# A change to a kernel

A Trainium2 kernel in raw Bass. Each change is traced through the code before it is run; then its result is given, and at the end why.

## The reference

~~~python
import numpy as np
import jax
import jax.numpy as jnp
def _softmax(x, axis=-1):
    return jax.nn.softmax(x, axis=axis)
def _gelu(x):
    return jax.nn.gelu(x, approximate=True)
def _silu(x):
    return jax.nn.silu(x)
def _sigmoid(x):
    return jax.nn.sigmoid(x)
def _layernorm(x, axis=-1, eps=1e-5):
    m = jnp.mean(x, axis=axis, keepdims=True)
    v = jnp.var(x, axis=axis, keepdims=True)
    return (x - m) / jnp.sqrt(v + eps)
def _scatter_add(tgt, idx, src, axis=0):
    return tgt.at[idx].add(src)
def _segment_sum(src, seg, n):
    return jax.ops.segment_sum(src, seg, n)
kernel_name = 'mk_prb_d1_jaxref_1024_081cb2'
def setup_inputs(seed: int = 0):
    np.random.seed(seed)
    _w = jnp.asarray
    def _L0_attn_setup():
        import jax, jax.numpy as jnp
        import numpy as np
        import math
        B, T, C = (2, 2048, 1024)
        H = 16
        D = C // H
        def alibi_slopes(n_heads):
            start = 2.0 ** (-2.0 ** (-(math.log2(n_heads) - 3)))
            return jnp.asarray([start * start ** i for i in range(n_heads)], dtype=jnp.float32)
        key = jax.random.key(seed)
        ks = jax.random.split(key, 6)
        x = jax.random.normal(ks[0], (B, T, C), dtype=jnp.float32)
        W_attn = jax.random.normal(ks[1], (C, 3 * C), dtype=jnp.float32) * 0.02
        b_attn = jnp.zeros((3 * C,), dtype=jnp.float32)
        W_proj = jax.random.normal(ks[2], (C, C), dtype=jnp.float32) * 0.02
        b_proj = jnp.zeros((C,), dtype=jnp.float32)
        temperature = jnp.ones((1,), dtype=jnp.float32) * 2.0
        return {'x': x, 'W_attn': W_attn, 'b_attn': b_attn, 'W_proj': W_proj, 'b_proj': b_proj, 'temperature': temperature}
    _L0_attn_in = _L0_attn_setup()
    def _L0_ffn_setup():
        import jax, jax.numpy as jnp
        import numpy as np
        DIM = 1024
        HIDDEN = 3072
        SCALE = 1.0 / 127.0
        def _dequant(w_int, dtype):
            return w_int.astype(dtype) * jnp.asarray(SCALE, dtype)
        key = jax.random.key(seed)
        k_x, k_g, k_u, k_d = jax.random.split(key, 4)
        x = jax.random.normal(k_x, (4, 2048, DIM), dtype=jnp.float32)
        w_gate = jax.random.randint(k_g, (HIDDEN, DIM), -127, 128, dtype=jnp.int32)
        w_up = jax.random.randint(k_u, (HIDDEN, DIM), -127, 128, dtype=jnp.int32)
        w_down = jax.random.randint(k_d, (DIM, HIDDEN), -127, 128, dtype=jnp.int32)
        return {'x': x, 'w_gate': w_gate, 'w_up': w_up, 'w_down': w_down}
    _L0_ffn_in = _L0_ffn_setup()
    _d = {
        "L0_attn_x": _L0_attn_in["x"],
        "L0_attn_W_attn": _L0_attn_in["W_attn"],
        "L0_attn_b_attn": _L0_attn_in["b_attn"],
        "L0_attn_W_proj": _L0_attn_in["W_proj"],
        "L0_attn_b_proj": _L0_attn_in["b_proj"],
        "L0_attn_temperature": _L0_attn_in["temperature"],
        "L0_ffn_w_gate": _L0_ffn_in["w_gate"],
        "L0_ffn_w_up": _L0_ffn_in["w_up"],
        "L0_ffn_w_down": _L0_ffn_in["w_down"],
    }
    _x0 = _d["L0_attn_x"]
    _d["L0_attn_x"] = jax.random.normal(jax.random.fold_in(jax.random.key(seed), 1), (8, 2048, 1024), dtype=_x0.dtype)
    del _x0
    return _d
def reference(L0_attn_x, L0_attn_W_attn, L0_attn_b_attn, L0_attn_W_proj, L0_attn_b_proj, L0_attn_temperature, L0_ffn_w_gate, L0_ffn_w_up, L0_ffn_w_down):
    def _L0_attn_ref(x, W_attn, b_attn, W_proj, b_proj, temperature):
        import jax, jax.numpy as jnp
        import numpy as np
        import math
        B, T, C = (2, 2048, 1024)
        H = 16
        D = C // H
        def alibi_slopes(n_heads):
            start = 2.0 ** (-2.0 ** (-(math.log2(n_heads) - 3)))
            return jnp.asarray([start * start ** i for i in range(n_heads)], dtype=jnp.float32)
        Bc, Tc, Cc = x.shape
        qkv = x @ W_attn + b_attn
        q, k, v = jnp.split(qkv, 3, axis=-1)
        q = q.reshape(Bc, Tc, H, D)
        k = k.reshape(Bc, Tc, H, D)
        v = v.reshape(Bc, Tc, H, D)
        scale = 1.0 / math.sqrt(D)
        att = jnp.einsum('bqhd,bkhd->bhqk', q, k) * scale
        att = att / temperature
        pos = jnp.arange(Tc, dtype=jnp.float32)
        rel = pos[None, :] - pos[:, None]
        slopes = alibi_slopes(H)
        bias = slopes[:, None, None] * rel[None, :, :]
        causal = pos[None, :] <= pos[:, None]
        bias = jnp.where(causal[None, :, :], bias, -jnp.inf)
        att = att + bias[None, :, :, :]
        w = jax.nn.softmax(att, axis=-1)
        y = jnp.einsum('bhqk,bkhd->bqhd', w, v).reshape(Bc, Tc, Cc)
        return y @ W_proj + b_proj
    def _L0_ffn_ref(x, w_gate, w_up, w_down):
        import jax, jax.numpy as jnp
        import numpy as np
        DIM = 1024
        HIDDEN = 3072
        SCALE = 1.0 / 127.0
        def _dequant(w_int, dtype):
            return w_int.astype(dtype) * jnp.asarray(SCALE, dtype)
        wg = _dequant(w_gate, x.dtype)
        wu = _dequant(w_up, x.dtype)
        wd = _dequant(w_down, x.dtype)
        gate = jnp.einsum('bsd,hd->bsh', x, wg)
        up = jnp.einsum('bsd,hd->bsh', x, wu)
        h = jax.nn.silu(gate) * up
        return jnp.einsum('bsh,dh->bsd', h, wd)
    x = L0_attn_x
    xn = _layernorm(x, axis=-1)
    x = x + _L0_attn_ref(xn, L0_attn_W_attn, L0_attn_b_attn, L0_attn_W_proj, L0_attn_b_proj, L0_attn_temperature) + _L0_ffn_ref(xn, L0_ffn_w_gate, L0_ffn_w_up, L0_ffn_w_down)
    return x
~~~

## The kernel

This version passes the check below. Parts that the changes do not touch are left out, as marked.

~~~python
import contextlib
import math
import numpy as np
import ml_dtypes
import concourse.bass as bass
import concourse.mybir as mybir
from concourse.bass_utils import run_bass_kernel_spmd
from concourse.alu_op_type import AluOpType
F32 = mybir.dt.float32
BF16 = mybir.dt.bfloat16
I32 = mybir.dt.int32
AF = mybir.ActivationFunctionType
AX = mybir.AxisListType
BF = ml_dtypes.bfloat16
C = 1024
H = 16
HID = 3072
DC = C // 128
HCN = HID // 128
HCP = HCN // 2
NHP = H // 2
KS = 67
KT = 98
VW = 65
NPT = 8
LEAD = 22.0
NF_ATT = 88
SEMS = (
    "l_const", "l_x0", "l_x1", "l_x2", "l_x3", "l_bv", "l_wv", "l_wq0", "l_wq1",
    "l_h00", "l_h01", "l_h02", "l_h03", "l_h10", "l_h11", "l_h12", "l_h13",
    "l_gu0", "l_gu1", "s_wd", "l_wd", "l_wp", "s_h0", "s_h1", "s_h2", "s_h3",
    "l_hb0", "l_hb1", "l_xr0", "l_xr1", "s_out0", "s_out1",
    "g_set", "g_th", "g_s",
    "v_t", "v_bp", "v_cbq", "v_ln", "v_xn", "v_q", "v_mx", "v_mc", "v_rc", "v_y", "v_h", "v_out",
    "a_c", "a_sd", "a_xe", "a_v", "a_k", "a_m", "a_e", "a_yt", "a_th", "a_g",
    "p_c", "p_xT", "p_v", "p_qk", "p_s", "p_m", "p_t", "p_av", "p_yt", "p_g", "p_u", "p_d",
)
def score_groups():
    out = []
    for n in range(4 * H):
        b = n % 4
        for i in range(4):
            for c in range(b):
                out.append((n, i, c * 512, 512, c))
            out.append((n, i, b * 512, (i + 1) * 128, b))
    return out
def key_groups():
    out = []
    for n in range(4 * H):
        b = n % 4
        for kt in range(4 * b):
            out.append((n, [(kt, 0, 0, 512)]))
        out.append((n, [(4 * b, 0, 0, 512)]))
        out.append((n, [(4 * b + 1, 1, 0, 384), (4 * b + 3, 3, 384, 128)]))
        out.append((n, [(4 * b + 2, 2, 0, 256)]))
    return out
def attention_plan(sg, tg):
    ls = {g[0]: s for s, g in enumerate(sg)}
    lt = {g[0]: t for t, g in enumerate(tg)}
    ft = {g[0]: t for t, g in reversed(list(enumerate(tg)))}
    sw = [g[3] / 512 for g in sg]
    tw = [sum(x[3] for x in g[1]) / 512 for g in tg]
    steps = []
    s = t = a = 0
    scum = tcum = 0.0
    m_from, m_at, t_at, y_at = {}, {}, {}, {}
    todo_m, todo_y = [], []
    qk, qk_half, misc_free = 0, 0, 0
    av_from = 0
    n_yt = 0
    while n_yt < 4 * NHP:
        k = len(steps)
        S, T, A, M = [], None, [], None
# ... lines 74 to 81 left out
        if t < len(tg) and m_at.get(tg[t][0], k) + 2 <= k:
            T = t
# ... lines 84 to 89 left out
            if ls[sg[s][0]] == s:
                todo_m.append(sg[s][0])
                m_from[sg[s][0]] = (scum + 2.5, k + 3)
            s += 1
        while a < t and len(A) < 2:
            n = tg[a][0]
            if t_at[a] + 2 > k or (ft[n] == a and k < av_from):
                break
            A.append(a)
            if lt[n] == a:
                av_from = k + 3
                if (n // 4) % 2:
                    y_at[n] = k + 3
                    todo_y.append(n)
            a += 1
        if qk_half:
            M = ("qk", qk, 1)
            qk, qk_half = qk + 1, 0
            misc_free = k + 2
        elif k >= misc_free:
            if todo_m and (scum >= m_from[todo_m[0]][0] or s == len(sg)) and k >= m_from[todo_m[0]][1]:
                n = todo_m.pop(0)
                m_at[n] = k
                M = ("m", n, 0)
                misc_free = k + 2
            elif qk < 8 * (NHP - 1) and scum >= 68 * (qk // 8) + 24 + 5 * (qk % 8):
                M = ("qk", qk, 0)
                qk_half = 1
            elif todo_y and k >= y_at[todo_y[0]]:
                n = todo_y.pop(0)
                M = ("yt", n, 0)
# ... lines 121 to 124 left out
def build_program(T):
    NT = T // 128
    NTB = T // 512
    nc = bass.Bass("TRN2", target_bir_lowering=False)
    def din(name, shape, dt):
        return nc.dram_tensor(name, shape, dt, kind="ExternalInput").ap()
# ... lines 131 to 136 left out
    bproj = din("bproj", [1, C], F32)
    temp = din("temp", [1, 1], F32)
    wg_r = din("wg_r", [HCP, 128, 2048], I32)
    wu_r = din("wu_r", [HCP, 128, 2048], I32)
    wd_r = din("wd_r", [HCP, 128, 2048], I32)
    ident = din("ident", [128, 128], BF16)
    masks = din("masks", [128, 256], BF16)
    slopes = din("slopes", [H, 3, T], BF16)
    ones_f = din("ones_f", [1, 128], F32)
    ones_b = din("ones_b", [33, 128], BF16)
    out_d = nc.dram_tensor("out", [T, C], F32, kind="ExternalOutput").ap()
    h_sc = nc.dram_tensor("h_sc", [NTB, 128, HCN * 512], BF16, kind="Internal").ap()
    wd_sc = nc.dram_tensor("wd_sc", [HCP, 128, 2048], BF16, kind="Internal").ap()
    st = contextlib.ExitStack()
    with st:
        E = st.enter_context
        sem = {s: E(nc.semaphore(s)) for s in SEMS}
        def sb(stack, name, shape, dt):
            return stack.enter_context(nc.sbuf_tensor(name, shape, dt))
        ident_s = sb(st, "ident_s", [128, 128], BF16)
        mask_s = sb(st, "mask_s", [128, 256], BF16)
        onesf_s = sb(st, "onesf_s", [1, 128], F32)
        onesb_s = sb(st, "onesb_s", [33, 128], BF16)
        bqk_s = sb(st, "bqk_s", [128, 16], F32)
        bpj_b = sb(st, "bpj_b", [33, C], BF16)
        temp_s = sb(st, "temp_s", [1, 1], F32)
        t8_s = sb(st, "t8_s", [1, 1], F32)
        c11_s = sb(st, "c11_s", [1, 1], F32)
        eps_s = sb(st, "eps_s", [128, 1], F32)
        cvec_s = sb(st, "cvec_s", [128, 1], F32)
        cbq_s = sb(st, "cbq_s", [128, 8], F32)
        nm = [sb(st, f"nm{i}", [128, 4 * KT], BF16) for i in range(2)]
        with contextlib.ExitStack() as s6:
            hb1 = sb(s6, "hb1", [128, HCN * 512], BF16)
        xnT = sb(st, "xnT", [128, DC * T], BF16)
        wgbuf = [sb(st, f"wgbuf{i}", [128, 2048], BF16) for i in range(2)]
        wubuf = [sb(st, f"wubuf{i}", [128, 2048], BF16) for i in range(2)]
        wpj_b = sb(st, "wpj_b", [128, DC * C], BF16)
# ... lines 175 to 177 left out
        YT = sb(st, "YT", [128, NHP * T], BF16)
# ... lines 179 to 187 left out
                bpj_f = sb(s2, "bpj_f", [1, C], F32)
# ... lines 189 to 210 left out
        with contextlib.ExitStack() as s4:
            ps_s = s4.enter_context(nc.psum_tensor("ps_s", [128, 1024], F32))
            ps_t = s4.enter_context(nc.psum_tensor("ps_t", [128, 1024], F32))
            ps_y = s4.enter_context(nc.psum_tensor("ps_y", [128, 512], F32))
            ps_m = s4.enter_context(nc.psum_tensor("ps_m", [128, 512], F32))
            ps_gu = s4.enter_context(nc.psum_tensor("ps_gu", [128, 1024], F32))
        with contextlib.ExitStack() as s5:
            ps_dn = s5.enter_context(nc.psum_tensor("ps_dn", [128, 2048], F32))
        block = E(nc.Block())
        sg = score_groups()
        tg = key_groups()
        steps = attention_plan(sg, tg)
        NU = 4 * H
        S0 = [sum(1 for g in sg if g[0] < n) for n in range(NU + 1)]
        T0 = [sum(1 for g in tg if g[0] < n) for n in range(NU + 1)]
        MC0 = [sum(3 if m % 4 else 2 for m in range(n)) for n in range(NU + 1)]
        NF = NTB * HCN
        FM = [NF_ATT * 16 * (k + 1) // len(steps) for k in range(len(steps))]
        hb = [hb0, hb1]
        qk_free = [4] + [FM[k] // 16 + 1 for k, x in enumerate(steps) if x[3] is not None and x[3][0] == "qk"
                         and x[3][1] % 8 == 7 and x[3][2]]
        xT3 = xnT.rearrange("p (d t) -> p d t", d=DC)
        m_users = [("a_k", 4)]
        def m_free(n):
            return m_users[n]
        n_q, n_k, n_yt = 4, 4, 0
        for _, _, _, M in steps:
            if M is None:
                continue
            if M[0] == "m":
                m_users.append(("a_m", M[1] + 1))
            elif M[0] == "yt":
                n_yt += 1
                m_users.append(("a_yt", n_yt))
            elif M[2]:
                if M[1] % 2:
                    n_k += 1
                    m_users.append(("a_k", n_k))
                else:
                    n_q += 1
                    m_users.append(("v_q", n_q))
        def pair_done(p):
            return T0[8 * (p + 1)]
        def units_ended(k, r):
            m0 = FM[k - 1] if k else 0
            return [f for f in range(NF_ATT) if m0 <= 16 * f + r < FM[k]]
        @block.sync
        def _(e):
            def shift(p, tc, k_not_q):
                par = p % 2
                if k_not_q:
                    e.wait_ge(sem["a_k"], 4 * p + tc + 1)
                else:
                    e.wait_ge(sem["v_q"], 4 * p + tc + 1)
                for j in range(2):
                    e.dma_start(out=(kx if k_not_q else qx)[par][j][0:64, tc * 512:(tc + 1) * 512],
                                in_=(kst if k_not_q else qst)[64 * j:64 * j + 64, tc * 512:(tc + 1) * 512]
                                ).then_inc(sem[f"l_h{par}{tc}"], 16)
            def pair_slopes(p):
                for j in range(2):
                    e.dma_start(out=kx[p % 2][j][64:67, :], in_=slopes[2 * p + j, :, :]).then_inc(
                        sem[f"l_h{p % 2}0"], 16)
            def store_h(f):
                tb, hc = f % 4, f // 4
                e.wait_ge(sem["v_h"], f + 1)
                e.dma_start(out=h_sc[tb, :, hc * 512:(hc + 1) * 512], in_=hst[tb][:, :]).then_inc(
                    sem[f"s_h{tb}"], 16)
            for i in range(NT):
                if i >= 4:
                    e.wait_ge(sem["v_xn"], i - 3)
                e.dma_start(out=xstage[i % 4][:, :], in_=xin[i * 128:(i + 1) * 128, :]).then_inc(
                    sem[f"l_x{i % 4}"], 16)
            e.wait_ge(sem["g_set"], 14)
# ... lines 284 to 322 left out
        def _(e):
            def cast_qk(p):
                e.dma_start(out=wqk_b[p % 2][:, :], in_=wqk_r[p, :, :]).then_inc(sem[f"l_wq{p % 2}"], 16)
            def cast_gu(j):
                e.dma_start(out=wgbuf[j % 2][:, :], in_=wg_r[j, :, :]).then_inc(sem[f"l_gu{j % 2}"], 16)
                e.dma_start(out=wubuf[j % 2][:, :], in_=wu_r[j, :, :]).then_inc(sem[f"l_gu{j % 2}"], 16)
# ... lines 329 to 332 left out
            cast_qk(0)
            e.memset(Vt.rearrange("p (g d) -> p g d", d=VW)[:, :, 64:65], 1.0).then_inc(sem["g_set"], 1)
            e.wait_ge(sem["g_set"], 1)
            e.memset(bpj_b[:, :], 0.0).then_inc(sem["g_set"], 1)
            for q in range(2):
                for j in range(2):
                    k = 2 + 3 * (2 * q + j)
                    e.wait_ge(sem["g_set"], k)
                    e.memset(qx[q][j][64:96, :], 1.0).then_inc(sem["g_set"], 1)
                    e.wait_ge(sem["g_set"], k + 1)
                    e.memset(kx[q][j][64:96, :], 0.0).then_inc(sem["g_set"], 1)
                    e.wait_ge(sem["g_set"], k + 2)
                    e.memset(kx[q][j][96:98, :], 1.0).then_inc(sem["g_set"], 1)
            e.wait_ge(sem["v_xn"], NT - 4)
            cast_gu(0)
            cast_gu(1)
            cast_qk(1)
            e.dma_start(out=wpj_b[:, :], in_=wproj_r[:, :]).then_inc(sem["l_wp"], 16)
            def silu(f):
                e.wait_ge(sem["a_th"], f + 1)
                e.tensor_scalar(th_s[f % 2][:, :], th_s[f % 2][:, :], 1.0, 1.0, AluOpType.add,
                                AluOpType.mult).then_inc(sem["g_th"], 1)
                e.wait_ge(sem["g_th"], f + 1)
                e.wait_ge(sem["a_g"], f + 1)
                if f >= 2:
                    e.wait_ge(sem["v_h"], f - 1)
                e.tensor_tensor(gs_s[f % 2][:, :], th_s[f % 2][:, :], gh_s[f % 2][:, :],
                                AluOpType.mult).then_inc(sem["g_s"], 1)
            for f in range(NF):
                silu(f)
                if f % 8 == 0 and f:
                    k = f // 8 - 1
                    if k + 2 < HCP:
                        e.wait_ge(sem["p_u"], 8 * (k + 1))
                        cast_gu(k + 2)
                for p in range(2, NHP):
# ... lines 369 to 371 left out
                if f % 8 == 4:
                    k = f // 8
                    if k < 6:
                        for j in range(2):
                            e.dma_start(out=wd_sc[2 * k + j, :, :], in_=wd_r[2 * k + j, :, :]).then_inc(
                                sem["s_wd"], 16)
            e.wait_ge(sem["p_av"], len(tg))
            for tt in range(2):
                e.dma_start(out=xres[tt][:, :], in_=xin[tt * 128:(tt + 1) * 128, :]).then_inc(
                    sem[f"l_xr{tt}"], 16)
            for tt in range(NT):
                e.wait_ge(sem["v_out"], 2 * tt + 2)
                e.dma_start(out=out_d[tt * 128:(tt + 1) * 128, :], in_=outsb[tt % 2][:, :]).then_inc(
                    sem[f"s_out{tt % 2}"], 16)
# ... lines 386 to 391 left out
        def _(e):
            def evac_q(p, tc):
                e.wait_ge(sem["p_qk"], 8 * p + 2 * tc + 1)
                if p:
                    e.wait_ge(sem[f"l_h{(p - 1) % 2}{tc}"], (96 if tc == 0 else 64) * ((p - 1) // 2 + 1))
                e.tensor_scalar(qst[:, tc * 512:(tc + 1) * 512], ps_m[:, :], cvec_s[:, :],
                                cbq_s[:, p:p + 1], AluOpType.mult, AluOpType.add).then_inc(sem["v_q"], 1)
            def gate_times_up(f):
                e.wait_ge(sem["g_s"], f + 1)
                e.wait_ge(sem["p_u"], f + 1)
                if f >= 4:
                    e.wait_ge(sem[f"s_h{f % 4}"], 16 * (f // 4))
                e.scalar_tensor_tensor(hst[f % 4][:, :], ps_gu[:, 512:1024], 1.0 / 127.0, gs_s[f % 2][:, :],
                                       AluOpType.mult, AluOpType.mult).then_inc(sem["v_h"], 1)
            e.memset(eps_s[:, :], 1e-5)
            e.memset(nm[0][:, :], 0.0)
            e.memset(nm[1][:, :], 0.0).then_inc(sem["v_t"], 1)
            e.wait_ge(sem["l_const"], 16 * 7)
            e.tensor_scalar(t8_s[0:1, :], temp_s[0:1, :], 8.0, None, AluOpType.mult).then_inc(sem["v_t"], 1)
            e.wait_ge(sem["v_t"], 2)
            e.reciprocal(c11_s[0:1, :], t8_s[0:1, :]).then_inc(sem["v_t"], 1)
            for i in range(NT + 1):
                if i < NT:
                    b = i % 4
                    e.wait_ge(sem[f"l_x{b}"], 16 * (i // 4 + 1))
                    for k in range(2):
                        e.bn_stats(st6[b][:, 6 * k:6 * k + 6], xstage[b][:, k * 512:(k + 1) * 512]).then_inc(
                            sem["v_ln"], 1)
                    e.wait_ge(sem["v_ln"], 4 * i + 1 if i else 2)
                    e.bn_aggr(mv[b][:, :], st6[b][:, :]).then_inc(sem["v_ln"], 1)
                if i:
                    b = (i - 1) % 4
                    e.wait_ge(sem["a_sd"], i)
                    e.reciprocal(rs[b][:, :], sd[b][:, :]).then_inc(sem["v_ln"], 1)
                    e.wait_ge(sem["v_ln"], 4 * i + (3 if i < NT else 0))
                    if i > 4:
                        e.wait_ge(sem["p_xT"], i - 4)
                    e.tensor_scalar(xn_st[b][:, :], xstage[b][:, :], mv[b][:, 0:1], rs[b][:, :],
                                    AluOpType.subtract, AluOpType.mult).then_inc(sem["v_xn"], 1)
                if i == 2:
                    e.wait_ge(sem["a_c"], 1)
                    e.tensor_scalar(cbq_s[:, :], bqk_s[:, 0:8], cvec_s[:, :], None, AluOpType.mult).then_inc(
                        sem["v_cbq"], 1)
                    e.wait_ge(sem["g_set"], 2)
                    e.tensor_scalar(bpj_f[0:1, :], bpj_f[0:1, :], 127.0, None, AluOpType.mult).then_inc(
                        sem["v_bp"], 1)
                    e.wait_ge(sem["v_bp"], 1)
                    e.tensor_copy(bpj_b[0:1, :], bpj_f[0:1, :]).then_inc(sem["v_bp"], 1)
                    e.wait_ge(sem["v_bp"], 2)
                    e.tensor_tensor(bpj_f[0:1, :], bpj_f[0:1, :], bpj_b[0:1, :], AluOpType.subtract).then_inc(
                        sem["v_bp"], 1)
                    e.wait_ge(sem["v_bp"], 3)
                    e.tensor_copy(bpj_b[32:33, :], bpj_f[0:1, :]).then_inc(sem["v_bp"], 1)
                    e.wait_ge(sem["v_cbq"], 1)
# ... lines 446 to 450 left out
            for k, (S, _, A, M) in enumerate(steps):
                for n in y_due:
# ... lines 453 to 457 left out
                        sem["v_rc"], 1)
                    e.wait_ge(sem["v_rc"], n + 1)
                    if p and j == 0:
                        e.wait_ge(sem["p_yt"], 4 * (p - 1) + b + 1)
                    e.scalar_tensor_tensor(
                        ysb[b].rearrange("p (i d) -> p i d", d=128)[:, :, j * 64:j * 64 + 64],
                        y3[:, :, 0:64], 127.0,
                        rc[:, par * 4:par * 4 + 4].unsqueeze(2).broadcast_to([128, 4, 64]),
                        AluOpType.mult, AluOpType.mult).then_inc(sem["v_y"], 1)
                y_due = [tg[a][0] for a in A if T0[tg[a][0] + 1] == a + 1]
                for s in S:
# ... lines 469 to 471 left out
                    e.wait_ge(sem["p_s"], s + 1)
                    e.tensor_reduce(cm[:, c0:c0 + 1], ps_s[:, s % 2 * 512:s % 2 * 512 + w], AX.X,
                                    AluOpType.max, negate=True).then_inc(sem["v_mx"], 1)
                    if S0[n + 1] == s + 1:
                        c3 = cm[:, par * 16:par * 16 + 16].rearrange("p (i c) -> p i c", c=4)
                        f3 = nmf[:, par * 4:par * 4 + 4].unsqueeze(2)
                        n3 = nm[par].rearrange("p (i c) -> p i c", c=KT)
                        c = MC0[n]
                        e.wait_ge(sem["v_mx"], s + 1)
                        if n == 0:
                            e.wait_ge(sem["v_t"], 1)
                        if b:
                            e.tensor_reduce(f3, c3[:, :, 0:b + 1], AX.X, AluOpType.min).then_inc(
                                sem["v_mc"], 1)
                            src = f3
                            c += 1
                            e.wait_ge(sem["v_mc"], c)
                        else:
                            src = c3[:, :, 0:1]
                        if n >= 2:
                            e.wait_ge(sem["p_m"], n - 1)
                        e.tensor_copy(n3[:, :, 96:97], src).then_inc(sem["v_mc"], 1)
                        e.wait_ge(sem["v_mc"], c + 1)
                        e.tensor_tensor(n3[:, :, 97:98], src, n3[:, :, 96:97], AluOpType.subtract).then_inc(
                            sem["v_mc"], 1)
                if M is not None and M[0] == "qk" and M[2] and M[1] % 2 == 0:
                    evac_q(M[1] // 8 + 1, M[1] % 8 // 2)
                for f in units_ended(k, 15):
                    gate_times_up(f)
            for f in range(NF_ATT, NF):
                gate_times_up(f)
            for tt in range(NT):
                e.wait_ge(sem["p_d"], tt + 1)
                e.wait_ge(sem[f"l_xr{tt % 2}"], 16 * (tt // 2 + 1))
                if tt >= 2:
                    e.wait_ge(sem[f"s_out{tt % 2}"], 16 * (tt // 2))
                for half in range(2):
                    bk = (tt % 2) * 2 + half
                    e.scalar_tensor_tensor(outsb[tt % 2][:, half * 512:(half + 1) * 512],
                                           ps_dn[:, bk * 512:(bk + 1) * 512], 1.0 / 127.0,
                                           xres[tt % 2][:, half * 512:(half + 1) * 512],
                                           AluOpType.mult, AluOpType.add).then_inc(sem["v_out"], 1)
        @block.scalar
        def _(e):
            def evac_k(p, tc):
                e.wait_ge(sem["p_qk"], 8 * p + 2 * tc + 2)
                if p:
                    e.wait_ge(sem[f"l_h{(p - 1) % 2}{tc}"], (96 if tc == 0 else 64) * ((p - 1) // 2 + 1))
                e.activation(kst[:, tc * 512:(tc + 1) * 512], (ps_m if p else ps_y)[:, :], AF.Identity,
                             bias=bqk_s[:, 8 + p:9 + p]).then_inc(sem["a_k"], 1)
            def tanh_gate(f):
                e.wait_ge(sem["p_g"], f + 1)
                if f >= 2:
                    e.wait_ge(sem["g_s"], f - 1)
                e.activation(th_s[f % 2][:, :], ps_gu[:, 0:512], AF.Tanh, scale=0.5 / 127.0).then_inc(
                    sem["a_th"], 1)
                e.activation(gh_s[f % 2][:, :], ps_gu[:, 0:512], AF.Copy, scale=0.5 / 127.0).then_inc(
                    sem["a_g"], 1)
            for dst, src in ((ident_s[:, :], ident[:, :]), (mask_s[:, :], masks[:, :]),
                             (onesf_s[:, :], ones_f[:, :]), (onesb_s[:, :], ones_b[:, :]),
                             (bqk_s[:, :], battn_qk[:, :]), (temp_s[:, :], temp[:, :]),
                             (bpj_f[:, :], bproj[:, :])):
                e.dma_start(out=dst, in_=src).then_inc(sem["l_const"], 16)
            e.wait_ge(sem["l_const"], 16 * 7)
            V3 = Vt.rearrange("p (g d) -> p g d", d=VW)
            for i in range(NT + 3):
                if i < NT:
                    b = i % 4
                    e.wait_ge(sem["v_ln"], 4 * i + 2 if i else 3)
                    e.activation(sd[b][:, :], mv[b][:, 1:2], AF.Sqrt, bias=eps_s[:, :]).then_inc(sem["a_sd"], 1)
                if i == 0:
                    e.wait_ge(sem["p_c"], 1)
                    e.activation(cvec_s[:, :], ps_m[:, 0:1], AF.Copy).then_inc(sem["a_c"], 1)
                if 2 <= i < NT + 2:
                    k = i - 2
                    e.wait_ge(sem["p_xT"], k + 1)
                    e.activation(xT3[:, :, k * 128:(k + 1) * 128],
                                 (ps_gu if k % 2 else ps_s).rearrange("p (d t) -> p d t", d=DC),
                                 AF.Copy).then_inc(sem["a_xe"], 1)
                if i >= 3:
                    tt = i - 3
                    for half in range(2):
# ... lines 554 to 556 left out
                            e.wait_ge(sem["g_set"], 1)
                        e.activation(V3[:, tt * H + half * 8:tt * H + half * 8 + 8, 0:64],
                                     ps_t[:, n % 2 * 512:n % 2 * 512 + 512].rearrange("p (g d) -> p g d", d=64),
                                     AF.Copy).then_inc(sem["a_v"], 1)
                if i >= 7 and i % 4 == 3:
                    evac_k(0, i // 4 - 1)
            evac_k(0, NTB - 1)
            n_yt = 0
            for k, (_, t, _, M) in enumerate(steps):
                if t is not None:
# ... lines 567 to 569 left out
                    if t >= NPT:
                        e.wait_ge(sem["p_av"], t - NPT + 1)
                    e.activation(pt[t % NPT][:, 0:w], ps_t[:, t % 2 * 512:t % 2 * 512 + w], AF.Exp).then_inc(
                        sem["a_e"], 1)
                for f in units_ended(k, 7):
                    tanh_gate(f)
                if M is None:
                    continue
                if M[0] == "m":
                    n = M[1]
                    h, b = n // 4, n % 4
                    e.wait_ge(sem["p_m"], n + 1)
                    e.activation(qx[h // 2 % 2][h % 2][96:98, b * 512:(b + 1) * 512], ps_m[96:98, :],
                                 AF.Copy).then_inc(sem["a_m"], 1)
                elif M[0] == "yt":
                    n = M[1]
                    p, b = n // 8, n % 4
                    n_yt += 1
                    e.wait_ge(sem["p_yt"], n_yt)
                    e.activation(YT[:, p * T + b * 512:p * T + (b + 1) * 512], ps_m[:, :], AF.Copy).then_inc(
                        sem["a_yt"], 1)
                elif M[2] and M[1] % 2:
# ... lines 592 to 595 left out
        def _(e):
            def q_or_k(p, u, ps, dcs):
                f0 = (u % 2) * 128
                tc = u // 2
                for dc in dcs:
                    mm = e.matmul(ps[:, :], wqk_b[p % 2][:, f0 + dc * 256:f0 + dc * 256 + 128],
                                  xnT[:, dc * T + tc * 512:dc * T + (tc + 1) * 512],
                                  start=(dc == 0), stop=(dc == DC - 1))
                return mm
            def gate_up(m0, m1):
                for m in range(m0, m1):
                    f, r = divmod(m, 16)
                    j, tb, dc = f // 8, f % 4, r % 8
                    if r == 0 and f % 8 == 0:
                        e.wait_ge(sem[f"l_gu{j % 2}"], 32 * (j // 2 + 1))
                    if r == 0 and f:
                        e.wait_ge(sem["a_g"], f)
                    if r == 8 and f:
                        e.wait_ge(sem["v_h"], f)
                    w = wubuf[j % 2] if r >= 8 else wgbuf[j % 2]
                    w0 = f // 4 % 2 * 1024 + dc * 128
                    mm = e.matmul(ps_gu[:, r // 8 * 512:r // 8 * 512 + 512], w[:, w0:w0 + 128],
                                  xnT[:, dc * T + tb * 512:dc * T + tb * 512 + 512],
                                  start=(dc == 0), stop=(dc == DC - 1))
                    if r == 7:
                        mm.then_inc(sem["p_g"], 1)
                    if r == 15:
                        mm.then_inc(sem["p_u"], 1)
            e.wait_ge(sem["l_const"], 16 * 7)
            e.wait_ge(sem["v_t"], 3)
            e.matmul(ps_m[:, 0:1], onesf_s[0:1, :], c11_s[0:1, :], start=True, stop=True).then_inc(sem["p_c"], 1)
            for i in range(NT + 2):
                if i < NT:
                    e.wait_ge(sem["v_xn"], i + 1)
                    if i >= 2:
                        e.wait_ge(sem["a_xe"], i - 1)
                    for dc in range(DC):
                        mm = e.matmul((ps_gu if i % 2 else ps_s)[:, dc * 128:dc * 128 + 128],
                                      xn_st[i % 4][:, dc * 128:(dc + 1) * 128], ident_s[:, :],
                                      start=(dc % 4 == 0), stop=(dc % 4 == 3))
                    mm.then_inc(sem["p_xT"], 1)
                if 1 <= i <= NT:
                    tt = i - 1
                    e.wait_ge(sem["a_xe"], tt + 1)
                    if i == 1:
                        e.wait_ge(sem["l_wv"], 64)
# ... lines 642 to 645 left out
                            e.wait_ge(sem["a_v"], n - 1)
# ... lines 647 to 654 left out
                if i >= 5 and i % 4 == 1:
# ... lines 656 to 658 left out
                        e.wait_ge(sem["a_c"], 1)
                    else:
                        e.wait_ge(sem["v_q"], tc)
                        e.wait_ge(sem["a_k"], tc)
                    q_or_k(0, 2 * tc, ps_m, range(DC)).then_inc(sem["p_qk"], 1)
                    q_or_k(0, 2 * tc + 1, ps_y, range(DC)).then_inc(sem["p_qk"], 1)
            e.wait_ge(sem["v_q"], NTB)
            e.wait_ge(sem["a_k"], NTB)
            e.wait_ge(sem["a_v"], 2 * NT)
            e.wait_ge(sem["g_set"], 14)
            n_m = 0
            for k, (S, t, A, M) in enumerate(steps):
                m0 = FM[k - 1] if k else 0
                mid = m0 + (FM[k] - m0 + 1) // 2
                if t is not None:
                    n, pieces = tg[t]
                    h, b = n // 4, n % 4
                    q_, k_ = qx[h // 2 % 2][h % 2], kx[h // 2 % 2][h % 2]
                    c0 = t % 2 * 512
                    if t >= 2:
                        e.wait_ge(sem["a_e"], t - 1)
                    if T0[n] == t:
                        e.wait_ge(sem["a_m"], n + 1)
                    for x, (kt, i0, off, w) in enumerate(pieces):
                        last = x == len(pieces) - 1
                        diag = kt >= 4 * b
                        mm = e.matmul(ps_t[:, c0 + off:c0 + off + w], k_[0:KT, kt * 128:(kt + 1) * 128],
                                      q_[0:KT, b * 512 + i0 * 128:(b + 1) * 512],
                                      start=(x == 0), stop=(last and not diag))
                        if diag:
                            mm = e.matmul(ps_t[:, c0 + off:c0 + off + 128], ident_s[:, :], mask_s[:, 128:256],
                                          start=False, stop=last)
                    mm.then_inc(sem["p_t"], 1)
                gate_up(m0, mid)
                for s in S:
                    n, i, c0, w, _ = sg[s]
                    h, b = n // 4, n % 4
                    par = h // 2 % 2
                    q_, k_ = qx[par][h % 2], kx[par][h % 2]
                    r0 = s % 2 * 512
                    if s >= 2:
                        e.wait_ge(sem["v_mx"], s - 1)
                    if S0[n] == s and h % 2 == 0:
                        e.wait_ge(sem[f"l_h{par}{b}"], (96 if b == 0 else 64) * (h // 4 + 1))
                    diag = c0 == b * 512
                    mm = e.matmul(ps_s[:, r0:r0 + w], q_[0:KS, b * 512 + i * 128:b * 512 + (i + 1) * 128],
                                  k_[0:KS, c0:c0 + w], start=True, stop=not diag)
                    if diag:
                        mm = e.matmul(ps_s[:, r0 + w - 128:r0 + w], ident_s[:, :], mask_s[:, 0:128],
                                      start=False, stop=True)
                    mm.then_inc(sem["p_s"], 1)
                gate_up(mid, FM[k])
                for a in A:
                    n, pieces = tg[a]
                    h = n // 4
                    e.wait_ge(sem["a_e"], a + 1)
                    if T0[n] == a and n:
                        e.wait_ge(sem["v_y"], n)
                    for x, (kt, i0, off, w) in enumerate(pieces):
                        for i in range(i0, 4):
                            c0 = off + (i - i0) * 128
                            mm = e.matmul(ps_y[:, i * VW:(i + 1) * VW], pt[a % NPT][:, c0:c0 + 128],
                                          Vt[:, (kt * H + h) * VW:(kt * H + h + 1) * VW],
                                          start=(T0[n] == a and x == 0 and i == i0),
                                          stop=(T0[n + 1] == a + 1 and i == 3))
                    mm.then_inc(sem["p_av"], 1)
                if M is None:
                    continue
                if not (M[0] == "qk" and M[2]):
                    e.wait_ge(sem[m_free(n_m)[0]], m_free(n_m)[1])
                if M[0] == "m":
                    n = M[1]
                    e.wait_ge(sem["v_mc"], MC0[n + 1])
                    for i in range(4):
                        mm = e.matmul(ps_m[0:KT, i * 128:(i + 1) * 128], nm[n % 2][:, i * KT:(i + 1) * KT],
                                      ident_s[:, :], start=(i == 0), stop=(i == 3))
                    mm.then_inc(sem["p_m"], 1)
                    n_m += 1
                elif M[0] == "yt":
                    n = M[1]
                    e.wait_ge(sem["v_y"], n + 1)
                    for i in range(4):
                        mm = e.matmul(ps_m[:, i * 128:(i + 1) * 128], ysb[n % 4][:, i * 128:(i + 1) * 128],
                                      ident_s[:, :], start=(i == 0), stop=(i == 3))
                    mm.then_inc(sem["p_yt"], 1)
                    n_m += 1
                elif M[2] == 0:
# ... lines 746 to 749 left out
                else:
                    q_or_k(M[1] // 8 + 1, M[1] % 8, ps_m, range(4, 8)).then_inc(sem["p_qk"], 1)
                    n_m += 1
            gate_up(NF_ATT * 16, NF * 16)
            e.wait_ge(sem["v_mx"], len(sg))
            e.wait_ge(sem["a_e"], len(tg))
            e.wait_ge(sem["a_yt"], 4 * NHP)
            e.wait_ge(sem["l_wp"], 16)
            e.wait_ge(sem["v_bp"], 4)
            for tt in range(NT):
# ... lines 760 to 762 left out
                    e.wait_ge(sem["v_out"], 2 * (tt - 1))
# ... lines 764 to 776 left out
                for hc in range(HCN):
                    for half in range(2):
                        mm = e.matmul(ps_dn[:, r0 + half * 512:r0 + half * 512 + 512],
                                      hb[tb % 2][:, hc * 512 + ts * 128:hc * 512 + ts * 128 + 128],
                                      wdres[:, hc * 1024 + half * 512:hc * 1024 + half * 512 + 512],
                                      start=False, stop=(hc == HCN - 1))
                mm.then_inc(sem["p_d"], 1)
    return nc
def _consts(T):
    start = 2.0 ** (-(2.0 ** -(math.log2(H) - 3)))
    slopes = np.array([start * start ** i for i in range(H)], dtype=np.float32)
    rest = slopes.astype(np.float64)[:, None] * np.arange(T, dtype=np.float64)[None, :]
    parts = []
    for _ in range(3):
        parts.append(rest.astype(np.float32).astype(BF))
        rest = rest - parts[-1].astype(np.float64)
    i = np.arange(128)
    masks = np.zeros((128, 256), dtype=np.float32)
    masks[:, 0:128][i[None, :] > i[:, None]] = -1e38
    masks[:, 128:256][i[:, None] > i[None, :]] = -1e38
    return {
        "ident": np.eye(128, dtype=BF),
        "masks": masks.astype(BF),
        "slopes": np.ascontiguousarray(np.stack(parts, axis=1)),
        "ones_f": np.ones((1, 128), dtype=np.float32),
        "ones_b": np.ones((33, 128), dtype=BF),
    }
def make_inputs(xb, W_attn, b_attn, W_proj, b_proj, temperature, wg, wu, wd, T):
    con = _consts(T)
    wgr = np.ascontiguousarray(
# ... lines 807 to 827 left out
def kernel(L0_attn_x, L0_attn_W_attn, L0_attn_b_attn, L0_attn_W_proj,
           L0_attn_b_proj, L0_attn_temperature, L0_ffn_w_gate, L0_ffn_w_up,
           L0_ffn_w_down):
    T = int(L0_attn_x.shape[1])
# ... lines 832 to 846 left out
~~~

## The check

Each version is built for the chip and then run in the instruction-level simulator with its race detector on. The run must end, and the outputs must be finite and agree with the reference within bounds. A version can fail by a data race, a semaphore race, a deadlock, NaN or inf, wrong values, a read of memory that it has not written, or a refusal by the build. The simulator fills memory that was never written with NaN and refuses most reads of bytes that still belong to an earlier tile.

## Change 1, to the kernel above

~~~diff
--- before.py
+++ after.py
@@ -20,7 +20,7 @@
 HCP = HCN // 2
 NHP = H // 2
 KS = 67
-KT = 98
+KT = 104
 VW = 65
 NPT = 8
 LEAD = 22.0
@@ -30,9 +30,9 @@
     "l_h00", "l_h01", "l_h02", "l_h03", "l_h10", "l_h11", "l_h12", "l_h13",
     "l_gu0", "l_gu1", "s_wd", "l_wd", "l_wp", "s_h0", "s_h1", "s_h2", "s_h3",
     "l_hb0", "l_hb1", "l_xr0", "l_xr1", "s_out0", "s_out1",
-    "g_set", "g_th", "g_s",
-    "v_t", "v_bp", "v_cbq", "v_ln", "v_xn", "v_q", "v_mx", "v_mc", "v_rc", "v_y", "v_h", "v_out",
-    "a_c", "a_sd", "a_xe", "a_v", "a_k", "a_m", "a_e", "a_yt", "a_th", "a_g",
+    "g_set", "g_th", "g_s", "g_mk",
+    "v_t", "v_bp", "v_cbq", "v_ln", "v_xn", "v_q", "v_mx", "v_mc", "v_m", "v_rc", "v_y", "v_h", "v_out",
+    "a_c", "a_sd", "a_xe", "a_v", "a_k", "a_e", "a_yt", "a_th", "a_g",
     "p_c", "p_xT", "p_v", "p_qk", "p_s", "p_m", "p_t", "p_av", "p_yt", "p_g", "p_u", "p_d",
 )
 def score_groups():
@@ -93,7 +93,7 @@
             s += 1
         while a < t and len(A) < 2:
             n = tg[a][0]
-            if t_at[a] + 2 > k or (ft[n] == a and k < av_from):
+            if t_at[a] + 3 > k or (ft[n] == a and k < av_from):
                 break
             A.append(a)
             if lt[n] == a:
@@ -140,7 +140,8 @@
     wu_r = din("wu_r", [HCP, 128, 2048], I32)
     wd_r = din("wd_r", [HCP, 128, 2048], I32)
     ident = din("ident", [128, 128], BF16)
-    masks = din("masks", [128, 256], BF16)
+    masks = din("masks", [128, 128], BF16)
+    tiles = din("tiles", [8, 512], BF16)
     slopes = din("slopes", [H, 3, T], BF16)
     ones_f = din("ones_f", [1, 128], F32)
     ones_b = din("ones_b", [33, 128], BF16)
@@ -154,7 +155,8 @@
         def sb(stack, name, shape, dt):
             return stack.enter_context(nc.sbuf_tensor(name, shape, dt))
         ident_s = sb(st, "ident_s", [128, 128], BF16)
-        mask_s = sb(st, "mask_s", [128, 256], BF16)
+        mask_s = sb(st, "mask_s", [128, 128], BF16)
+        tile_s = sb(st, "tile_s", [128, 512], BF16)
         onesf_s = sb(st, "onesf_s", [1, 128], F32)
         onesb_s = sb(st, "onesb_s", [33, 128], BF16)
         bqk_s = sb(st, "bqk_s", [128, 16], F32)
@@ -165,7 +167,7 @@
         eps_s = sb(st, "eps_s", [128, 1], F32)
         cvec_s = sb(st, "cvec_s", [128, 1], F32)
         cbq_s = sb(st, "cbq_s", [128, 8], F32)
-        nm = [sb(st, f"nm{i}", [128, 4 * KT], BF16) for i in range(2)]
+        nm = [sb(st, f"nm{i}", [128, KT], BF16) for i in range(2)]
         with contextlib.ExitStack() as s6:
             hb1 = sb(s6, "hb1", [128, HCN * 512], BF16)
         xnT = sb(st, "xnT", [128, DC * T], BF16)
@@ -229,6 +231,7 @@
         hb = [hb0, hb1]
         qk_free = [4] + [FM[k] // 16 + 1 for k, x in enumerate(steps) if x[3] is not None and x[3][0] == "qk"
                          and x[3][1] % 8 == 7 and x[3][2]]
+        MK = [sum(1 for g in tg[:t + 1] if g[1][0][0] >= g[0] % 4 * 4) for t in range(len(tg))]
         xT3 = xnT.rearrange("p (d t) -> p d t", d=DC)
         m_users = [("a_k", 4)]
         def m_free(n):
@@ -238,7 +241,7 @@
             if M is None:
                 continue
             if M[0] == "m":
-                m_users.append(("a_m", M[1] + 1))
+                m_users.append(("v_m", M[1] + 1))
             elif M[0] == "yt":
                 n_yt += 1
                 m_users.append(("a_yt", n_yt))
@@ -342,7 +345,7 @@
                     e.wait_ge(sem["g_set"], k + 1)
                     e.memset(kx[q][j][64:96, :], 0.0).then_inc(sem["g_set"], 1)
                     e.wait_ge(sem["g_set"], k + 2)
-                    e.memset(kx[q][j][96:98, :], 1.0).then_inc(sem["g_set"], 1)
+                    e.memset(kx[q][j][96:KT, :], 1.0).then_inc(sem["g_set"], 1)
             e.wait_ge(sem["v_xn"], NT - 4)
             cast_gu(0)
             cast_gu(1)
@@ -358,8 +361,7 @@
                     e.wait_ge(sem["v_h"], f - 1)
                 e.tensor_tensor(gs_s[f % 2][:, :], th_s[f % 2][:, :], gh_s[f % 2][:, :],
                                 AluOpType.mult).then_inc(sem["g_s"], 1)
-            for f in range(NF):
-                silu(f)
+            def casts_after(f):
                 if f % 8 == 0 and f:
                     k = f // 8 - 1
                     if k + 2 < HCP:
@@ -375,6 +377,22 @@
                         for j in range(2):
                             e.dma_start(out=wd_sc[2 * k + j, :, :], in_=wd_r[2 * k + j, :, :]).then_inc(
                                 sem["s_wd"], 16)
+            def causal(t):
+                pieces = tg[t][1]
+                e.wait_ge(sem["a_e"], t + 1)
+                for x, (_, _, off, _) in enumerate(pieces):
+                    se = e.affine_select(pt[t % NPT][:, off:off + 128], pt[t % NPT][:, off:off + 128],
+                                         [[1, 128]], AluOpType.is_ge, 0.0, base=0, channel_multiplier=-1)
+                se.then_inc(sem["g_mk"], 1)
+            for k, (_, t, _, _) in enumerate(steps):
+                if t is not None and tg[t][1][0][0] >= tg[t][0] % 4 * 4:
+                    causal(t)
+                for f in units_ended(k, 7):
+                    silu(f)
+                    casts_after(f)
+            for f in range(NF_ATT, NF):
+                silu(f)
+                casts_after(f)
             e.wait_ge(sem["p_av"], len(tg))
             for tt in range(2):
                 e.dma_start(out=xres[tt][:, :], in_=xin[tt * 128:(tt + 1) * 128, :]).then_inc(
@@ -406,7 +424,7 @@
             e.memset(eps_s[:, :], 1e-5)
             e.memset(nm[0][:, :], 0.0)
             e.memset(nm[1][:, :], 0.0).then_inc(sem["v_t"], 1)
-            e.wait_ge(sem["l_const"], 16 * 7)
+            e.wait_ge(sem["l_const"], 16 * 8)
             e.tensor_scalar(t8_s[0:1, :], temp_s[0:1, :], 8.0, None, AluOpType.mult).then_inc(sem["v_t"], 1)
             e.wait_ge(sem["v_t"], 2)
             e.reciprocal(c11_s[0:1, :], t8_s[0:1, :]).then_inc(sem["v_t"], 1)
@@ -475,7 +493,7 @@
                     if S0[n + 1] == s + 1:
                         c3 = cm[:, par * 16:par * 16 + 16].rearrange("p (i c) -> p i c", c=4)
                         f3 = nmf[:, par * 4:par * 4 + 4].unsqueeze(2)
-                        n3 = nm[par].rearrange("p (i c) -> p i c", c=KT)
+                        n3 = nm[par][:, 96:KT].rearrange("p (i c) -> p i c", c=2)
                         c = MC0[n]
                         e.wait_ge(sem["v_mx"], s + 1)
                         if n == 0:
@@ -490,12 +508,21 @@
                             src = c3[:, :, 0:1]
                         if n >= 2:
                             e.wait_ge(sem["p_m"], n - 1)
-                        e.tensor_copy(n3[:, :, 96:97], src).then_inc(sem["v_mc"], 1)
+                        e.tensor_copy(n3[:, :, 0:1], src).then_inc(sem["v_mc"], 1)
                         e.wait_ge(sem["v_mc"], c + 1)
-                        e.tensor_tensor(n3[:, :, 97:98], src, n3[:, :, 96:97], AluOpType.subtract).then_inc(
+                        e.tensor_tensor(n3[:, :, 1:2], src, n3[:, :, 0:1], AluOpType.subtract).then_inc(
                             sem["v_mc"], 1)
                 if M is not None and M[0] == "qk" and M[2] and M[1] % 2 == 0:
                     evac_q(M[1] // 8 + 1, M[1] % 8 // 2)
+                if M is not None and M[0] == "m":
+                    n = M[1]
+                    h, b = n // 4, n % 4
+                    e.wait_ge(sem["p_m"], n + 1)
+                    e.tensor_tensor(
+                        qx[h // 2 % 2][h % 2][96:KT, b * 512:(b + 1) * 512].rearrange("p (i q) -> p i q", i=4),
+                        ps_m[96:KT, 0:128].unsqueeze(1).broadcast_to([8, 4, 128]),
+                        tile_s[96:KT, :].rearrange("p (i q) -> p i q", i=4), AluOpType.mult).then_inc(
+                            sem["v_m"], 1)
                 for f in units_ended(k, 15):
                     gate_times_up(f)
             for f in range(NF_ATT, NF):
@@ -530,9 +557,9 @@
             for dst, src in ((ident_s[:, :], ident[:, :]), (mask_s[:, :], masks[:, :]),
                              (onesf_s[:, :], ones_f[:, :]), (onesb_s[:, :], ones_b[:, :]),
                              (bqk_s[:, :], battn_qk[:, :]), (temp_s[:, :], temp[:, :]),
-                             (bpj_f[:, :], bproj[:, :])):
+                             (bpj_f[:, :], bproj[:, :]), (tile_s[96:KT, :], tiles[:, :])):
                 e.dma_start(out=dst, in_=src).then_inc(sem["l_const"], 16)
-            e.wait_ge(sem["l_const"], 16 * 7)
+            e.wait_ge(sem["l_const"], 16 * 8)
             V3 = Vt.rearrange("p (g d) -> p g d", d=VW)
             for i in range(NT + 3):
                 if i < NT:
@@ -575,13 +602,7 @@
                     tanh_gate(f)
                 if M is None:
                     continue
-                if M[0] == "m":
-                    n = M[1]
-                    h, b = n // 4, n % 4
-                    e.wait_ge(sem["p_m"], n + 1)
-                    e.activation(qx[h // 2 % 2][h % 2][96:98, b * 512:(b + 1) * 512], ps_m[96:98, :],
-                                 AF.Copy).then_inc(sem["a_m"], 1)
-                elif M[0] == "yt":
+                if M[0] == "yt":
                     n = M[1]
                     p, b = n // 8, n % 4
                     n_yt += 1
@@ -621,7 +642,7 @@
                         mm.then_inc(sem["p_g"], 1)
                     if r == 15:
                         mm.then_inc(sem["p_u"], 1)
-            e.wait_ge(sem["l_const"], 16 * 7)
+            e.wait_ge(sem["l_const"], 16 * 8)
             e.wait_ge(sem["v_t"], 3)
             e.matmul(ps_m[:, 0:1], onesf_s[0:1, :], c11_s[0:1, :], start=True, stop=True).then_inc(sem["p_c"], 1)
             for i in range(NT + 2):
@@ -678,16 +699,12 @@
                     if t >= 2:
                         e.wait_ge(sem["a_e"], t - 1)
                     if T0[n] == t:
-                        e.wait_ge(sem["a_m"], n + 1)
+                        e.wait_ge(sem["v_m"], n + 1)
                     for x, (kt, i0, off, w) in enumerate(pieces):
                         last = x == len(pieces) - 1
-                        diag = kt >= 4 * b
                         mm = e.matmul(ps_t[:, c0 + off:c0 + off + w], k_[0:KT, kt * 128:(kt + 1) * 128],
                                       q_[0:KT, b * 512 + i0 * 128:(b + 1) * 512],
-                                      start=(x == 0), stop=(last and not diag))
-                        if diag:
-                            mm = e.matmul(ps_t[:, c0 + off:c0 + off + 128], ident_s[:, :], mask_s[:, 128:256],
-                                          start=False, stop=last)
+                                      start=(x == 0), stop=last)
                     mm.then_inc(sem["p_t"], 1)
                 gate_up(m0, mid)
                 for s in S:
@@ -712,6 +729,8 @@
                     n, pieces = tg[a]
                     h = n // 4
                     e.wait_ge(sem["a_e"], a + 1)
+                    if pieces[0][0] >= 4 * (n % 4):
+                        e.wait_ge(sem["g_mk"], MK[a])
                     if T0[n] == a and n:
                         e.wait_ge(sem["v_y"], n)
                     for x, (kt, i0, off, w) in enumerate(pieces):
@@ -729,10 +748,8 @@
                 if M[0] == "m":
                     n = M[1]
                     e.wait_ge(sem["v_mc"], MC0[n + 1])
-                    for i in range(4):
-                        mm = e.matmul(ps_m[0:KT, i * 128:(i + 1) * 128], nm[n % 2][:, i * KT:(i + 1) * KT],
-                                      ident_s[:, :], start=(i == 0), stop=(i == 3))
-                    mm.then_inc(sem["p_m"], 1)
+                    e.matmul(ps_m[0:KT, 0:128], nm[n % 2][:, :], ident_s[:, :], start=True,
+                             stop=True).then_inc(sem["p_m"], 1)
                     n_m += 1
                 elif M[0] == "yt":
                     n = M[1]
@@ -791,12 +808,13 @@
         parts.append(rest.astype(np.float32).astype(BF))
         rest = rest - parts[-1].astype(np.float64)
     i = np.arange(128)
-    masks = np.zeros((128, 256), dtype=np.float32)
-    masks[:, 0:128][i[None, :] > i[:, None]] = -1e38
-    masks[:, 128:256][i[:, None] > i[None, :]] = -1e38
+    masks = np.zeros((128, 128), dtype=np.float32)
+    masks[i[None, :] > i[:, None]] = -1e38
+    tiles = np.repeat(np.repeat(np.eye(4, dtype=np.float32), 2, axis=0), 128, axis=1)
     return {
         "ident": np.eye(128, dtype=BF),
         "masks": masks.astype(BF),
+        "tiles": tiles.astype(BF),
         "slopes": np.ascontiguousarray(np.stack(parts, axis=1)),
         "ones_f": np.ones((1, 128), dtype=np.float32),
         "ones_b": np.ones((33, 128), dtype=BF),
~~~

### Trace

1. Hunks, in order.
 - `KT` 98→104. Semaphores gain `g_mk`, `v_m`; lose `a_m`.
 - `attention_plan`: A lags T by three steps, not two.
 - `masks` halves to 128 columns; new `tiles` [8,512] and `tile_s` [128,512].
 - `nm` becomes [128,KT]; `MK` counts diagonal groups; `m_users` names `v_m`.
 - Pool: `kx` rows 96:104 set to 1; the silu loop is stepped; `causal(t)` runs `affine_select` on `pt`.
 - `l_const` waits go to 128.
 - Vector: `n3` over columns 96:104; a new `tensor_tensor` writes `qx` rows 96:104.
 - Scalar: `tile_s` DMA added, `a_m` evacuation removed.
 - PE: T waits `v_m`, mask matmul removed; A waits `g_mk`; one "m" matmul.
 - `_consts`: `masks` and `tiles`.

2. Space. Per partition `nm` falls from 1568 to 416 bytes, `mask_s` loses 256 and `tile_s` adds 1024. The net is 384 bytes less.

3. Is the maximum routed to the right query block? `n3` puts high and low parts in columns 96+2i and 97+2i. The matmul with `ident_s` gives `ps_m[0:104, 0:128]`, row 96+2i+c being part c of block i. `np.repeat(np.eye(4), 2, axis=0)` has rows 2i and 2i+1 equal to one only in block i's 128 columns. So block i of `qx` gets its two rows and zero in the other six. `kx` rows 96:104 are one, so the sum is high plus low. Correct for i=0, 1 and 3.

4. Is the new Vector operation legal? Its operands start at partition 96 with 8 partitions: one PSUM input, one SBUF input, bf16 output to SBUF. The Trainium skill (PSUM) allows at most one tensor input from PSUM, and that holds. `tile_s[96:KT]` is loaded by the eighth constant DMA, and the Vector waits for `16 * 8`. Columns 0:96 of `nm` are zeroed by the memsets before any use.

5. Are `ps_m` and `qx` ordered? The Vector waits `p_m` n+1, and the next `ps_m` user waits `v_m` n+1 through `m_users`. T waits `v_m` n+1 at `T0[n] == t`. Earlier readers of that `qx` region are matmuls issued before the "m" matmul; TensorE completes matmuls in program order, so `p_m` covers them. The removed `a_m` has no printed waiter left. The `qx`/`kx` allocation is left out and is not guessed at.

6. Is the mask geometry right? `pt` has key on partition p and query on column j; the predicate is j−p ≥ 0, kept, otherwise filled with 0.0. Diagonal blocks start at `off`: 0 for kt=4b, 0 and 384 for the pair (4b+1, 4b+3), 0 for 4b+2. All four are covered.

7. Can PE read `pt` before Pool is done? For unit 0, groups 0..2 give MK=1, 2, 3. For unit 1 (b=1), groups 3..6 are full and 7..9 give 4, 5, 6. A waits `g_mk` at `MK[a]`, and Pool increments once per diagonal group in t order. The pair's first select carries no increment; the cores work on their own partitions, each in order, so the second's completion on all eight covers it. Exp t waits `p_av` t−7, which follows the A of t−8, which itself waited for Pool. No race remains.

8. Can the longer lag deadlock the eight `pt` slots? With one T per step and a unit ending at group L, its last A is at step L+3 and the next unit may begin at L+6. A three-group unit then issues L+1, L+2 at L+6 and L+3 at L+7; the next starts at L+10. At L+9, T is L+9 and Exp needs A of L+1, issued at L+6; at L+10 it needs L+2. The backlog stays within eight. The hidden plan lines could only be seen to change pacing if printed.

9. Does Pool's new order close a cycle? At step k it runs `causal(t)` and then `silu(f)`; ACT runs Exp and then tanh in the same order, and PE issues T first. `casts_after(f)` waits `p_u` at f, met by units before f. The Vector's `p_m` wait comes after its `v_mx` increments of the step, which PE's S needs first. No cycle appears in the printed lines.

10. What does Exp now see above the diagonal? Before, `mask_s[:, 128:256]` added −1e38 ahead of Exp, giving 0. Now PSUM holds score + slope·(k−q) minus the causal row maximum, and k−q reaches 127 inside a diagonal block. Head 0's slope is `start` = 2^(−0.5) = 0.7071, so the term reaches 89.80.

11. Could the scores pull that below the fp32 limit? fp32 exp overflows above about 88.72, and bf16 has nearly the same range. Normalised rows times weights of 0.02·√1024 give q and k a deviation near 0.64; the dot over 64 is near 3.3, and division by 8·2 gives about 0.2. The difference to the row maximum moves the exponent by a few tenths; a drop of 1.08 is needed. At query 0 of the first block, where the maximum is that one score, key 127 gives about 89.8. Exp therefore writes inf into `pt`, in group 0 and in nearly every diagonal block of head 0.

12. Does the inf reach the output? `affine_select` replaces exactly those elements by 0.0 before A reads them, since `g_mk` orders it. If the fill is a selection, the output stays finite and correct. Yet an inf is an instruction's result on the way, and the simulator can object at that Exp, earlier than the select.

13. Weighing. Data paths, semaphores, slots and operands close. The one fault is the certain overflow of head 0 at the first diagonal group, harmless to final values but non-finite in `pt`. The forecast is inf on the way; the remaining chance is that only outputs are tested for finiteness, in which case the riskiest access, the in-place select on `pt`, is closed by `e.wait_ge(sem["g_mk"], MK[a])`.

Verdict before the run: it produces NaN or inf (chance of passing: 36 in 100).

### Result

The version produced NaN or inf.

~~~text
NonfiniteError: dt.float32@ps_t_set:[[1024, 128], [1, 512]]_acted has 3 nonfinite elements, 0.00457763671875%
~~~

## Trying a fix

Steps 10 and 11 found it. The message's 3 nonfinite elements of `ps_t` [128, 512] are the entries with k−q of 127 (one) and 126 (two), at about 89.8 and 89.1. Its percentage is 3/65536. Exp needs a lower argument, whose factor the normalisation cancels.

~~~diff
--- before.py
+++ after.py
@@ -166,4 +166,5 @@
         c11_s = sb(st, "c11_s", [1, 1], F32)
         eps_s = sb(st, "eps_s", [128, 1], F32)
+        shift_s = sb(st, "shift_s", [128, 1], F32)
         cvec_s = sb(st, "cvec_s", [128, 1], F32)
         cbq_s = sb(st, "cbq_s", [128, 8], F32)
@@ -423,4 +424,5 @@
                                        AluOpType.mult, AluOpType.mult).then_inc(sem["v_h"], 1)
             e.memset(eps_s[:, :], 1e-5)
+            e.memset(shift_s[:, :], -8.0)
             e.memset(nm[0][:, :], 0.0)
             e.memset(nm[1][:, :], 0.0).then_inc(sem["v_t"], 1)
@@ -597,5 +599,6 @@
                     if t >= NPT:
                         e.wait_ge(sem["p_av"], t - NPT + 1)
-                    e.activation(pt[t % NPT][:, 0:w], ps_t[:, t % 2 * 512:t % 2 * 512 + w], AF.Exp).then_inc(
+                    e.activation(pt[t % NPT][:, 0:w], ps_t[:, t % 2 * 512:t % 2 * 512 + w], AF.Exp,
+                                 bias=shift_s[:, :]).then_inc(
                         sem["a_e"], 1)
                 for f in units_ended(k, 7):
~~~

The largest argument falls to about 82, finite in fp32 and bf16. Every weight gains the factor exp(−8), also in the sum from the ones column of `Vt`, so the likely division by that sum cancels it. `shift_s` takes 4 bytes per partition and is ordered before Exp as `eps_s` is before Sqrt. The remaining risk is a second fault in the select or its semaphores, never reached by the first run. Chance of passing: 85 in 100.

The patched version passed the check.

The patched version passed: with the shift no Exp result is refused, and `affine_select`, `g_mk` and the three-step lag ran to bounded outputs. It was not run on a chip. The patch cures the overflow and keeps the whole change. It gives up 8 units of exponent at Exp's low end. The message names no positions, so the three entries are inferred. That the normalisation cancels exp(−8) rests on left-out lines; the pass supports it.

## Why change 1 failed

The deciding rule, that an activation's non-finite result is refused where the activation produces it, comes from the message, since the check asks for finite outputs and otherwise lists NaN or inf without saying where. The overflow comes from the code's arithmetic. Before the change, the matmul that added `mask_s[:, 128:256]` protected Exp: the masked argument was near −1e38 and Exp returned 0. Whether a chip's output would have suffered without the shift is open; a true selection would discard the inf, and that was not run on a chip.

The trace in hindsight. Steps 10 and 11 decided it, and step 12 placed the refusal at Exp, ahead of the select, which the message confirms. The first result settles that at least an activation's result is tested for finiteness, and not only the outputs. The patched version keeps `tile_s`, `v_m`, `n3`, `g_mk` and the select, so its pass supports steps 3 to 7 and 9 in the simulator. Step 8's backlog bound was hand-run for short units and rests partly on left-out lines of `attention_plan`; the pass shows that this schedule ends, not that the bound is exact. Step 11's spread to "nearly every diagonal block of head 0" was not shown, as the first run stopped at one Exp.

To carry over. When a causal mask moves from before Exp to after it, compute the largest exponent over the masked positions too, since the row maximum covers only unmasked keys: here the steepest slope times 127 against about 88.72.
